# A change to a kernel

A Trainium2 kernel in Tile for eight cores. Each change is traced through the code before it is run; then its result is given, and at the end why.

## The inputs

From the reference program:

~~~python
kernel_name = 'mk_seq_preln_d1_jaxref_r4_848234'
_drawn_inputs = setup_float32
def setup_float32(seed: int=0):
    np.random.seed(seed)
    _w = jnp.asarray
    def _L0_attn_setup():
        import jax, jax.numpy as jnp
        import numpy as np
        N_EMBD = 256
        N_HEAD = 16
        HEAD_DIM = N_EMBD // N_HEAD
        LATENT_DIM = N_EMBD // 2
        B, T = (4, 512)
        key = jax.random.key(0)
        ks = jax.random.split(key, 5)
        def init(k, fan_in, fan_out):
            bound = 1.0 / np.sqrt(fan_in)
            return jax.random.uniform(k, (fan_in, fan_out), jnp.float32, -bound, bound)
        return {'x': jax.random.normal(ks[0], (B, T, N_EMBD), jnp.float32), 'Wc_down': init(ks[1], N_EMBD, LATENT_DIM), 'Wq_up': init(ks[2], LATENT_DIM, N_EMBD), 'Wkv_up': init(ks[3], LATENT_DIM, 2 * HEAD_DIM), 'Wc_proj': init(ks[4], N_EMBD, N_EMBD)}
    _L0_attn_in = _L0_attn_setup()
    def _L0_ffn_setup():
        import jax, jax.numpy as jnp
        import numpy as np
        B, S, N_EMBD = (4, 1024, 256)
        HIDDEN = 4 * N_EMBD
        M_BITS_FC = 3
        M_BITS_PROJ = 3
        BLOCK_K = 32
        def block_quant(v, m_bits, bk):
            *lead, K = v.shape
            vb = v.reshape(*lead, K // bk, bk)
            amax = jnp.max(jnp.abs(vb), axis=-1, keepdims=True)
            tiny = jnp.asarray(2.0 ** (-126), v.dtype)
            e = jnp.floor(jnp.log2(jnp.maximum(amax, tiny)))
            scale = jnp.exp2(e - m_bits)
            q = jnp.round(vb / scale) * scale
            q = vb + jax.lax.stop_gradient(q - vb)
            return q.reshape(v.shape)
        def lowprec_linear(x, w, b, m_bits, bk):
            xq = block_quant(x, m_bits, bk)
            wq = block_quant(w, m_bits, bk)
            return jnp.einsum('bsk,nk->bsn', xq, wq) + b
        key = jax.random.key(0)
        k0, k1, k2 = jax.random.split(key, 3)
        x = jax.random.normal(k0, (B, S, N_EMBD), jnp.float32)
        w_fc = jax.random.normal(k1, (HIDDEN, N_EMBD), jnp.float32) * (1.0 / np.sqrt(N_EMBD))
        b_fc = jnp.zeros((HIDDEN,), jnp.float32)
        w_proj = jax.random.normal(k2, (N_EMBD, HIDDEN), jnp.float32) * (1.0 / np.sqrt(HIDDEN))
        b_proj = jnp.zeros((N_EMBD,), jnp.float32)
        return {'x': x, 'w_fc': w_fc, 'b_fc': b_fc, 'w_proj': w_proj, 'b_proj': b_proj}
    _L0_ffn_in = _L0_ffn_setup()
    _d = {'L0_attn_x': _L0_attn_in['x'], 'L0_attn_Wc_down': _L0_attn_in['Wc_down'], 'L0_attn_Wq_up': _L0_attn_in['Wq_up'], 'L0_attn_Wkv_up': _L0_attn_in['Wkv_up'], 'L0_attn_Wc_proj': _L0_attn_in['Wc_proj'], 'L0_ffn_w_fc': _L0_ffn_in['w_fc'], 'L0_ffn_b_fc': _L0_ffn_in['b_fc'], 'L0_ffn_w_proj': _L0_ffn_in['w_proj'], 'L0_ffn_b_proj': _L0_ffn_in['b_proj']}
    _x0 = _d['L0_attn_x']
    _d['L0_attn_x'] = jax.random.normal(jax.random.fold_in(jax.random.key(0), 1), (8, 1024, 256), dtype=_x0.dtype)
    del _x0
    return _d
def setup_float32(seed=0):
    import zlib
    import numpy as np
    out = dict(_drawn_inputs(seed))
    spreads = {'L0_ffn_b_fc': (0.0, 0.1), 'L0_ffn_b_proj': (0.0, 0.1)}
    factors = {}
    for name, (base, spread) in spreads.items():
        noise = np.random.default_rng([zlib.crc32(name.encode()), seed]).standard_normal(out[name].shape)
        drawn = base * np.exp(spread * noise) if base else spread * noise
        out[name] = jnp.asarray(drawn.astype(out[name].dtype))
    for name, factor in factors.items():
        out[name] = (out[name] * factor).astype(out[name].dtype)
    return out
def setup_inputs():
    return {k: jnp.asarray(v).astype(jnp.bfloat16) for k, v in setup_float32(0).items()}
~~~

## The kernel

This version passes the check below. Lines that stand in the diff are not repeated here, as marked.

~~~python
from concourse import mybir
from concourse.masks import make_identity
F32 = mybir.dt.float32
BF = mybir.dt.bfloat16
I32 = mybir.dt.int32
ACT = mybir.ActivationFunctionType
ALU = mybir.AluOpType
AX = mybir.AxisListType
T = 1024
C = 256
NT = 8
# ... lines 12 to 18 stand in the diff
    x = ins["L0_attn_x"][0]
    wc, wq, wkv, wp = (ins["L0_attn_" + n] for n in ("Wc_down", "Wq_up", "Wkv_up", "Wc_proj"))
    wfc, bfc, wpr, bpr = (ins["L0_ffn_" + n] for n in ("w_fc", "b_fc", "w_proj", "b_proj"))
    out = outs[0]
# ... lines 23 to 29 stand in the diff
    ):
        x_sb = cst.tile([128, NT, C], BF, name="x_sb")
        xr = x.rearrange("(i p) c -> p i c", p=128)
        nc.sync.dma_start(out=x_sb[:, 0:1], in_=xr[:, 0:1])
        wc_sb = cst.tile([128, 2, 128], BF, name="wc_sb")
        nc.scalar.dma_start(out=wc_sb[:], in_=wc[:, :].rearrange("(k p) l -> p k l", p=128))
        wq_sb = cst.tile([128, 256], BF, name="wq_sb")
        nc.scalar.dma_start(out=wq_sb[:], in_=wq[:, :])
        wkv_sb = cst.tile([128, 32], BF, name="wkv_sb")
# ... lines 39 to 99 stand in the diff
                              in1=cm.rearrange("p (h b) -> p h b", b=4).unsqueeze(2).to_broadcast([128, nh, 32, 4]), op=ALU.add)
# ... lines 101 to 173 stand in the diff
            i, j, half = ch
            p = pp.tile([128, 2, 4, 128], BF, name="p")
            S.activation(p[:].rearrange("p g a t -> p (g a t)"), sp[:].rearrange("p g n -> p (g n)"), ACT.Exp, scale=0.25)
            if j == i:
                pf = p[:].rearrange("p g a t -> p (g a) t")
# ... lines 179 to 322 stand in the diff
            while n < len(chunks) or bg or avq:
                if n < len(chunks):
# ... lines 325 to 343 stand in the diff
~~~

## The check

Each version is built for the chip and then run in the instruction-level simulator with its race detector on. The run must end, and the outputs must be finite and agree with the reference within bounds. A version can fail by a data race, a semaphore race, a deadlock, NaN or inf, wrong values, a read of memory that it has not written, or a refusal by the build. The simulator fills memory that was never written with NaN and refuses most reads of bytes that still belong to an earlier tile. Tile gives a tile its slot at its first write; tiles of one tag take their slots in the order in which the code first writes them, while other ready work may be reordered; a deadlock over slots is found when the kernel is built.

## Change 1, to the kernel above

~~~diff
--- before.py
+++ after.py
@@ -12,7 +12,8 @@
 H = 16
 HID = 1024
 def input_shard_spec():
-    return {"L0_attn_x": (("core_a", "core_b", "hbm"), None, None)}
+    ax = ("core_a", "core_b", "hbm")
+    return {"L0_attn_x": (ax, None, None), "L0_ffn_w_fc": (ax, None), "L0_ffn_w_proj": (None, ax)}
 def kernel(tc, ins, outs):
     nc = tc.nc
     V, S, G, PE = nc.vector, nc.scalar, nc.gpsimd, nc.tensor
@@ -23,7 +24,7 @@
     with (
         tc.sbuf_pool(name="const", bufs=1) as cst,
         tc.sbuf_pool(name="work", bufs=2) as wk,
-        tc.sbuf_pool(name="prob", bufs=6) as pp,
+        tc.sbuf_pool(name="prob", bufs=10) as pp,
         tc.psum_pool(name="big", bufs=2) as psb,
         tc.psum_pool(name="avp", bufs=1) as psa,
         tc.psum_pool(name="misc", bufs=3) as psm,
@@ -39,61 +40,53 @@
         nc.sync.dma_start(out=wkv_sb[:], in_=wkv[:, :])
         nc.sync.dma_start(out=x_sb[:, 1:4], in_=xr[:, 1:4])
         nc.sync.dma_start(out=x_sb[:, 4:8], in_=xr[:, 4:8])
+        ws_sb = cst.tile([128, 512], BF, name="ws_sb")
+        nc.sync.dma_start(out=ws_sb[:, 0:256], in_=wfc[:, :])
+        nc.sync.dma_start(out=ws_sb[:, 256:512].rearrange("p (n k) -> p n k", n=2), in_=wpr[:, :].rearrange("(n p) k -> p n k", p=128))
         wp_sb = cst.tile([128, 2, 256], BF, name="wp_sb")
-        nc.scalar.dma_start(out=wp_sb[:], in_=wp[:, :].rearrange("(k p) c -> p k c", p=128))
-        wfc_sb = cst.tile([128, 8, 256], BF, name="wfc_sb")
-        nc.sync.dma_start(out=wfc_sb[:], in_=wfc[:, :].rearrange("(n p) k -> p n k", p=128))
-        wpr_sb = cst.tile([128, 2, 1024], BF, name="wpr_sb")
-        nc.sync.dma_start(out=wpr_sb[:], in_=wpr[:, :].rearrange("(n p) k -> p n k", p=128))
-        bfc_sb = cst.tile([1, HID], BF, name="bfc_sb")
-        nc.scalar.dma_start(out=bfc_sb[:], in_=bfc[:].unsqueeze(0))
+        nc.sync.dma_start(out=wp_sb[:], in_=wp[:, :].rearrange("(k p) c -> p k c", p=128))
+        bfc_sb = cst.tile([33, 512], BF, name="bfc_sb")
+        V.memset(bfc_sb[:], 0.0)
         bpr_sb = cst.tile([128, C], BF, name="bpr_sb")
-        nc.scalar.dma_start(out=bpr_sb[:], in_=bpr[:].unsqueeze(0).to_broadcast([128, C]))
+        nc.sync.dma_start(out=bfc_sb[0:1], in_=bfc[0:512].unsqueeze(0))
+        nc.sync.dma_start(out=bfc_sb[32:33], in_=bfc[512:1024].unsqueeze(0))
+        nc.sync.dma_start(out=bpr_sb[:], in_=bpr[:].unsqueeze(0).to_broadcast([128, C]))
         idn = cst.tile([128, 128], BF, name="idn")
         make_identity(nc, idn[:])
-        prm = cst.tile([128, 32, 4], BF, name="prm")
-        V.tensor_copy(prm[:], idn[:].rearrange("p (b k) -> p k b", b=4))
-        ones = cst.tile([1, 128], BF, name="ones")
-        V.memset(ones[:], 1.0)
-        sel = cst.tile([1, 4, 32], BF, name="sel")
-        V.memset(sel[:], 0.0)
-        V.memset(sel[:, :, 16:17], 1.0)
         wq_pad = cst.tile([128, 16, 32], BF, name="wq_pad")
         V.memset(wq_pad[:], 0.0)
-        V.tensor_copy(wq_pad[:, :, 0:16], wq_sb[:].rearrange("p (h d) -> p h d", d=16))
         wk_pad = cst.tile([128, 4, 32], BF, name="wk_pad")
         V.memset(wk_pad[:], 0.0)
-        V.tensor_copy(wk_pad[:, :, 0:16], wkv_sb[:, 0:16].unsqueeze(1).to_broadcast([128, 4, 16]))
+        ones = cst.tile([33, 128], BF, name="ones")
+        V.memset(ones[:], 1.0)
+        prm = cst.tile([128, 32, 4], BF, name="prm")
+        bfc_p = cst.tile([33, 4, 32, 4], BF, name="bfc_p")
         qT = cst.tile([128, NT, 4, 128], BF, name="qT")
         kT = cst.tile([128, NT, 128], BF, name="kT")
         v_ext = cst.tile([128, NT, 17], BF, name="v_ext")
         V.memset(v_ext[:, :, 16:17], 1.0)
         latT = cst.tile([128, NT, 128], BF, name="latT")
+        rcs = cst.tile([128, NT, H], F32, name="rcs")
+        st1 = cst.tile([128, NT, 6], F32, name="st1")
+        mv1 = cst.tile([128, NT, 2], F32, name="mv1")
+        rs1 = cst.tile([128, NT], F32, name="rs1")
         obuf = cst.tile([128, NT, C], BF, name="obuf")
         every = cst.tile([128, 8, NT, C], BF, name="every")
-        def rstd_of(mv, n, tag):
-            v = wk.tile([128, n], F32, name=f"v{tag}")
-            V.tensor_scalar(v[:], mv[:, :, 1], 1e-5, None, op0=ALU.add)
-            sh = wk.tile([128, n], I32, name=f"sh{tag}")
-            V.tensor_scalar(sh[:], v[:].bitcast(I32), 1, None, op0=ALU.logical_shift_right)
-            y0 = wk.tile([128, n], I32, name=f"y0{tag}")
-            V.tensor_scalar(y0[:], sh[:], -1.0, float(0x5F3759DF), op0=ALU.mult, op1=ALU.add)
-            w = y0[:].bitcast(F32)
-            for it, c in enumerate((3.0, 12.0, 768.0)):
-                t = wk.tile([128, n], F32, name=f"t{it}{tag}")
-                V.tensor_tensor(out=t[:], in0=w, in1=w, op=ALU.mult)
-                V.tensor_tensor(out=t[:], in0=t[:], in1=v[:], op=ALU.mult)
-                w2 = wk.tile([128, n], F32, name=f"w{it}{tag}")
-                V.scalar_tensor_tensor(out=w2[:], in0=t[:], scalar=c, in1=w, op0=ALU.subtract, op1=ALU.mult)
-                w = w2[:]
-            r = wk.tile([128, n], F32, name=f"r{tag}")
-            V.tensor_scalar(r[:], w, -1.0 / 8192.0, None, op0=ALU.mult)
-            return r
+        wsh = cst.tile([128, 512], BF, name="wsh")
+        wall = cst.tile([128, 8, 512], BF, name="wall")
+        mhalf = cst.tile([128, 2], F32, name="mhalf")
+        G.memset(mhalf[:], -0.5)
+        def rstd(r, var, n):
+            ve = wk.tile([128, n], F32, name="ve", padded_shape=[128, 2])
+            G.tensor_scalar(ve[:], var, 1e-5, None, op0=ALU.add)
+            G.tensor_tensor(out=r, in0=ve[:], in1=mhalf[:, 0:n], op=ALU.pow)
         def magic(am, n, tag):
             e = wk.tile([128, n], I32, name=f"e{tag}")
             V.tensor_scalar(e[:], am.bitcast(I32), 0x7F800000, None, op0=ALU.bitwise_and)
+            yield 0.12
             cm = wk.tile([128, n], BF, name=f"cm{tag}")
             V.tensor_scalar(cm[:], e[:].bitcast(F32), 2.0 ** -126, 24.0, op0=ALU.max, op1=ALU.mult)
+            yield 0.12
             return cm
         def q_z(eng, z, v, cm, nh):
             eng.tensor_tensor(out=z.rearrange("p (h k b) -> p h k b", k=32, b=4), in0=v.rearrange("p (h b k) -> p h k b", b=4, k=32),
@@ -101,73 +94,91 @@
         def q_sub(eng, z, cm, nh):
             zv = z.rearrange("p (h k b) -> p h k b", k=32, b=4)
             eng.tensor_tensor(out=zv, in0=zv, in1=cm.rearrange("p (h b) -> p h b", b=4).unsqueeze(2).to_broadcast([128, nh, 32, 4]), op=ALU.subtract)
-        def ln1(i):
-            st = wk.tile([128, 6], F32, name="st1")
-            V.bn_stats(out=st[:], in_=x_sb[:, i])
-            mv = wk.tile([128, 1, 2], F32, name="mv1")
-            V.bn_aggr(out=mv[:, 0], in_=st[:])
-            r = rstd_of(mv, 1, "l1")
-            xn = wk.tile([128, C], BF, name="xn", bufs=4)
-            V.tensor_scalar(xn[:], x_sb[:, i], mv[:, 0, 0:1], r[:], op0=ALU.subtract, op1=ALU.mult)
-            return xn
-        def qkv(i, lat, cp):
-            xn = ln1(i)
-            yield 3 * lat
-            tp = psm.tile([128, 2, 128], BF, name="tp", tag="m")
+        def qkv(i0, n, first=False):
+            for i in range(i0, i0 + n):
+                V.bn_stats(out=st1[:, i], in_=x_sb[:, i])
+                yield 0.34
+            for i in range(i0, i0 + n):
+                V.bn_aggr(out=mv1[:, i], in_=st1[:, i])
+                yield 0.1
+            rstd(rs1[:, i0:i0 + n], mv1[:, i0:i0 + n, 1], n)
+            yield 1
+            xn = wk.tile([128, n, C], BF, name="xn", padded_shape=[128, 2, C])
+            for i in range(i0, i0 + n):
+                V.tensor_scalar(xn[:, i - i0], x_sb[:, i], mv1[:, i, 0:1], rs1[:, i:i + 1], op0=ALU.subtract, op1=ALU.mult)
+                yield 0.26
+            yield 1
+            tp = psm.tile([128, 2, n, 128], BF, name="tp", tag="m", padded_shape=[128, 2, 4, 128])
+            for i in range(n):
+                for k in range(2):
+                    PE.transpose(tp[:, k, i], xn[:, i, k * 128:(k + 1) * 128], idn[:])
+            yield 1
+            xnT = wk.tile([128, 2, n, 128], BF, name="xnT", padded_shape=[128, 2, 2, 128])
+            V.tensor_copy(xnT[:], tp[:])
+            yield 0.2 * n
+            yield 1
+            lp = psm.tile([128, n, 128], F32, name="lp", tag="m", padded_shape=[128, 4, 128])
             for k in range(2):
-                PE.transpose(tp[:, k], xn[:, k * 128:(k + 1) * 128], idn[:])
-            xnT = wk.tile([128, 2, 128], BF, name="xnT")
-            V.tensor_copy(xnT[:], tp[:])
-            yield lat
-            lp = psm.tile([128, 128], F32, name="lp", tag="m")
-            for k in range(2):
-                PE.matmul(lp[:], lhsT=wc_sb[:, k], rhs=xnT[:, k], start=(k == 0), stop=(k == 1))
-            V.tensor_copy(latT[:, i], lp[:])
-            yield lat
+                PE.matmul(lp[:].rearrange("p n t -> p (n t)"), lhsT=wc_sb[:, k], rhs=xnT[:, k].rearrange("p n t -> p (n t)"), start=(k == 0), stop=(k == 1))
+            yield 1
+            V.tensor_copy(latT[:, i0:i0 + n], lp[:])
+            yield 0.2 * n
+            yield 1
             kp = psm.tile([128, 512], F32, name="kp", tag="m")
-            PE.matmul(kp[:, 0:128], lhsT=wk_pad[:].rearrange("p g d -> p (g d)"), rhs=latT[:, i], start=True, stop=False, skip_group_check=True)
-            PE.matmul(kp[:, 0:128], lhsT=sel[:].rearrange("p g d -> p (g d)"), rhs=ones[:], start=False, stop=True, skip_group_check=True)
-            PE.matmul(kp[:, 128:144], lhsT=latT[:, i], rhs=wkv_sb[:, 16:32], start=False, stop=True, skip_group_check=True)
-            qp = psm.tile([128, 4, 128], F32, name="qp", tag="m")
-            for a in range(4):
-                PE.matmul(qp[:, a], lhsT=wq_pad[:, 4 * a:4 * a + 4].rearrange("p g d -> p (g d)"), rhs=latT[:, i], start=True, stop=True)
-            cp(kT[:, i], kp[:, 0:128])
-            V.tensor_copy(v_ext[:, i, 0:16], kp[:, 128:144])
-            cp(qT[:, i], qp[:])
-        w1T = cst.tile([128, 2, HID], BF, name="w1T")
-        w2T = cst.tile([128, 8, C], BF, name="w2T")
-        bfc_p = cst.tile([1, 8, 32, 4], BF, name="bfc_p")
-        def quant_weights():
+            lat = latT[:, i0:i0 + n].rearrange("p n t -> p (n t)")
+            PE.matmul(kp[:, 0:n * 128], lhsT=wk_pad[:].rearrange("p g d -> p (g d)"), rhs=lat, start=True, stop=True, skip_group_check=True)
+            if first:
+                qp = psm.tile([128, 4, 128], F32, name="qp", tag="m")
+                for a in range(4):
+                    PE.matmul(qp[:, a], lhsT=wq_pad[:, 4 * a:4 * a + 4].rearrange("p g d -> p (g d)"), rhs=latT[:, i0], start=True, stop=True)
+            for i in range(i0, i0 + n):
+                PE.matmul(kp[:, 256 + 16 * (i - i0):272 + 16 * (i - i0)], lhsT=latT[:, i], rhs=wkv_sb[:, 16:32], start=False, stop=True, skip_group_check=True)
+            yield 1
+            V.tensor_copy(kT[:, i0:i0 + n], kp[:, 0:n * 128].rearrange("p (n t) -> p n t", n=n))
+            yield 0.2 * n
+            if first:
+                S.copy(qT[:, i0, 0:2], qp[:, 0:2])
+                V.tensor_copy(qT[:, i0, 2:4], qp[:, 2:4])
+                yield 0.35
+            V.tensor_copy(v_ext[:, i0:i0 + n, 0:16], kp[:, 256:256 + 16 * n].rearrange("p (n d) -> p n d", d=16))
+            yield 0.1
+            if first:
+                return
+            for i in range(i0, i0 + n):
+                qp = psm.tile([128, 4, 128], F32, name="qp", tag="m")
+                for a in range(4):
+                    PE.matmul(qp[:, a], lhsT=wq_pad[:, 4 * a:4 * a + 4].rearrange("p g d -> p (g d)"), rhs=latT[:, i], start=True, stop=True)
+                yield 1
+                V.tensor_copy(qT[:, i], qp[:])
+                yield 0.6
+        def weights():
+            V.tensor_copy(prm[:], idn[:].rearrange("p (b k) -> p k b", b=4))
+            yield 0.2
+            am = wk.tile([128, 16], F32, name="wam")
+            V.tensor_reduce(am[:], ws_sb[:].rearrange("p (b k) -> p b k", k=32), axis=AX.X, op=ALU.max, apply_absolute_value=True)
+            yield 0.6
+            cm = yield from magic(am[:], 16, "w")
+            z = wk.tile([128, 512], BF, name="wz")
+            q_z(G, z[:], ws_sb[:], cm[:], 4)
+            yield 2
+            q_sub(V, z[:], cm[:], 4)
+            yield 0.4
+            yield 1
+            ps = psm.tile([128, 4, 128], BF, name="wps", tag="m", padded_shape=[128, 8, 128])
+            for k in range(4):
+                PE.transpose(ps[:, k], z[:, k * 128:(k + 1) * 128], prm[:].rearrange("p k b -> p (k b)") if k < 2 else idn[:])
+            yield 1
+            V.tensor_copy(wsh[:], ps[:].rearrange("p k n -> p (k n)"))
+            yield 0.35
+            cc.remote_dma_broadcast_einops(wall[:], wsh[:], remote_sem=cc.sems[8], repeat="R p f -> S p R f")
+            cc.wait_inc(cc.sems[8], 16, acquire=[wall[:]])
             G.tensor_copy(bfc_p[:], bfc_sb[:].rearrange("p (h b k) -> p h k b", b=4, k=32))
-            w1f = wfc_sb[:].rearrange("p n k -> p (n k)")
-            w2f = wpr_sb[:].rearrange("p n k -> p (n k)")
-            for part in range(4):
-                w = (w1f if part < 2 else w2f)[:, (part % 2) * 1024:(part % 2 + 1) * 1024]
-                am = wk.tile([128, 32], F32, name="wam")
-                V.tensor_reduce(am[:], w.rearrange("p (b k) -> p b k", k=32), axis=AX.X, op=ALU.max, apply_absolute_value=True)
-                cm = magic(am[:], 32, "w")
-                z = wk.tile([128, 1024], BF, name="wz")
-                q_z(G, z[:], w, cm[:], 8)
-                yield 3
-                q_sub(V, z[:], cm[:], 8)
-                yield 2
-                ps = psm.tile([128, 8, 128], BF, name="wps", tag="m")
-                if part < 2:
-                    for r in range(4):
-                        for k in range(2):
-                            PE.transpose(ps[:, r * 2 + k], z[:, r * 256 + k * 128:r * 256 + (k + 1) * 128], prm[:].rearrange("p k b -> p (k b)"))
-                    V.tensor_copy(w1T[:, :, part * 512:(part + 1) * 512].rearrange("p k (r n) -> p r k n", n=128), ps[:].rearrange("p (r k) n -> p r k n", k=2))
-                else:
-                    for r in range(8):
-                        PE.transpose(ps[:, r], z[:, r * 128:(r + 1) * 128], idn[:])
-                    V.tensor_copy(w2T[:, :, (part - 2) * 128:(part - 1) * 128], ps[:])
-                yield 1
         def scores(ch):
             i, j, half = ch
             sp = psb.tile([128, 2, 512], F32, name="sp", tag="b")
             for gb in range(2):
                 g = 2 * half + gb
-                PE.matmul(sp[:, gb], lhsT=kT[32 * g:32 * g + 17, j], rhs=qT[32 * g:32 * g + 17, i], start=True, stop=True,
+                PE.matmul(sp[:, gb], lhsT=kT[32 * g:32 * g + 32, j], rhs=qT[32 * g:32 * g + 32, i], start=True, stop=True,
                           tile_position=(32 * g, 0))
             return sp
         def expo(ch, sp):
@@ -179,144 +190,231 @@
                 G.affine_select(out=pf, in_=pf, pattern=[[0, 8], [1, 128]], compare_op=ALU.is_ge, fill=0.0, base=0, channel_multiplier=-1)
             return p
         x1bs, xqTs = {}, {}
-        def mid(i, av):
-            rc = wk.tile([128, H], F32, name="rc")
-            V.reciprocal(rc[:], av[:, :, 16])
+        def norm(i, av):
+            V.reciprocal(rcs[:, i], av[:, :, 16])
             y = wk.tile([128, H, 16], BF, name="y")
-            V.tensor_tensor(out=y[:], in0=av[:, :, 0:16], in1=rc[:].unsqueeze(2).to_broadcast([128, H, 16]), op=ALU.mult)
+            V.tensor_tensor(out=y[:], in0=av[:, :, 0:16], in1=rcs[:, i].unsqueeze(2).to_broadcast([128, H, 16]), op=ALU.mult)
+            return y
+        def mid(i, y):
+            fast = i == NT - 1
             yf = y[:].rearrange("p h d -> p (h d)")
             yield 1
-            tp = psm.tile([128, 2, 128], BF, name="tpy", tag="m")
+            tp = psm.tile([128, 2, 128], BF, name="tpy", tag="m", padded_shape=[128, 8, 128])
             for k in range(2):
                 PE.transpose(tp[:, k], yf[:, k * 128:(k + 1) * 128], idn[:])
+            yield 1
             yT = wk.tile([128, 2, 128], BF, name="yT")
             V.tensor_copy(yT[:], tp[:])
-            yield 1
-            op = psm.tile([128, C], F32, name="op", tag="m")
+            yield 0.2
+            yield 1
+            op = psm.tile([128, C], F32, name="op", tag="m", padded_shape=[128, 512])
             for k in range(2):
                 PE.matmul(op[:], lhsT=yT[:, k], rhs=wp_sb[:, k], start=(k == 0), stop=(k == 1))
+            yield 1
             x1 = wk.tile([128, C], F32, name="x1")
             V.tensor_tensor(out=x1[:], in0=op[:], in1=x_sb[:, i], op=ALU.add)
+            yield 0.34
+            st = wk.tile([128, 6], F32, name="st2")
+            V.bn_stats(out=st[:], in_=x1[:])
+            yield 0.34
+            mv = wk.tile([128, 2], F32, name="mv2")
+            V.bn_aggr(out=mv[:], in_=st[:])
+            r = wk.tile([128, 1], F32, name="r2")
+            rstd(r[:], mv[:, 1:2], 1)
             x1b = wk.tile([128, C], F32, name="x1b", bufs=8)
             G.tensor_tensor(out=x1b[:], in0=x1[:], in1=bpr_sb[:], op=ALU.add)
             x1bs[i] = x1b
-            st = wk.tile([128, 6], F32, name="st2")
-            V.bn_stats(out=st[:], in_=x1[:])
-            mv = wk.tile([128, 1, 2], F32, name="mv2")
-            V.bn_aggr(out=mv[:, 0], in_=st[:])
-            r = rstd_of(mv, 1, "l2")
+            yield 0.1
+            yield 1
             xc = wk.tile([128, C], F32, name="xc")
-            V.tensor_scalar(xc[:], x1[:], mv[:, 0, 0:1], r[:], op0=ALU.subtract, op1=ALU.mult)
+            V.tensor_scalar(xc[:], x1[:], mv[:, 0:1], r[:], op0=ALU.subtract, op1=ALU.mult)
+            yield 0.26
             am = wk.tile([128, 8], F32, name="am1")
             V.tensor_reduce(am[:], xc[:].rearrange("p (b k) -> p b k", k=32), axis=AX.X, op=ALU.max, apply_absolute_value=True)
-            cm = magic(am[:], 8, "x")
+            yield 0.34
+            cm = yield from magic(am[:], 8, "x")
             z = wk.tile([128, C], BF, name="zx")
-            q_z(G, z[:], xc[:], cm[:], 2)
+            q_z(V if fast else G, z[:], xc[:], cm[:], 2)
+            yield 0.34 if fast else 1
             q_sub(V, z[:], cm[:], 2)
-            yield 7
-            ps = psm.tile([128, 2, 128], BF, name="xqp", tag="m")
+            yield 0.25
+            yield 1
+            ps = psm.tile([128, 2, 128], BF, name="xqp", tag="m", padded_shape=[128, 8, 128])
             for k in range(2):
                 PE.transpose(ps[:, k], z[:, k * 128:(k + 1) * 128], idn[:])
+            yield 1
             xqT = wk.tile([128, 2, 128], BF, name="xqT", bufs=8)
             V.tensor_copy(xqT[:], ps[:])
+            yield 0.2
             xqTs[i] = xqT
         def ffn1(i):
             hp = psb.tile([128, 2, 512], F32, name="hp", tag="b")
             bf = bfc_p[:].rearrange("p h k b -> p (h k b)")
             for nh in range(2):
-                PE.matmul(hp[:, nh], lhsT=ones[:], rhs=bf[:, nh * 512:(nh + 1) * 512], start=True, stop=False)
+                PE.matmul(hp[:, nh], lhsT=ones[32 * nh:32 * nh + 1], rhs=bf[32 * nh:32 * nh + 1], start=True, stop=False, tile_position=(32 * nh, 0))
+            for nh in range(2):
                 for k in range(2):
-                    PE.matmul(hp[:, nh], lhsT=xqTs[i][:, k], rhs=w1T[:, k, nh * 512:(nh + 1) * 512], start=False, stop=(k == 1))
+                    PE.matmul(hp[:, nh], lhsT=xqTs[i][:, k], rhs=wall[:, nh * 4:(nh + 1) * 4, k * 128:(k + 1) * 128], start=False, stop=(k == 1))
             return hp
         def gelu(i, hp):
-            hs = wk.tile([128, HID], F32, name="hs", bufs=3)
-            S.activation(hs[:], hp[:].rearrange("p a n -> p (a n)"), ACT.Gelu)
+            hs = wk.tile([128, HID], F32, name="hs", bufs=6)
+            for nh in range(2 if i == NT - 1 else 1):
+                w = slice(nh * 512, nh * 512 + 512) if i == NT - 1 else slice(0, HID)
+                S.activation(hs[:, w], hp[:].rearrange("p a n -> p (a n)")[:, w], ACT.Gelu)
             return hs
-        def ffn2(i, hs):
-            hv = hs[:].rearrange("p (h k b) -> p h b k", k=32, b=4)
-            am = wk.tile([128, 32], F32, name="am2")
-            V.tensor_reduce(am[:].rearrange("p (h b) -> p h b", b=4), hv, axis=AX.X, op=ALU.max, apply_absolute_value=True)
-            cm = magic(am[:], 32, "h")
-            z = wk.tile([128, HID], BF, name="zh")
-            cb = cm[:].rearrange("p (h b) -> p h b", b=4).unsqueeze(2).to_broadcast([128, 8, 32, 4])
-            zv = z[:].rearrange("p (h k b) -> p h k b", k=32, b=4)
-            G.tensor_tensor(out=zv, in0=hs[:].rearrange("p (h k b) -> p h k b", k=32, b=4), in1=cb, op=ALU.add)
-            V.tensor_tensor(out=zv, in0=zv, in1=cb, op=ALU.subtract)
-            yield 6
-            ps = psm.tile([128, 8, 128], BF, name="hqp", tag="m")
-            for b in range(8):
-                PE.transpose(ps[:, b], z[:, b * 128:(b + 1) * 128], idn[:])
-            hqT = wk.tile([128, 8, 128], BF, name="hqT")
-            V.tensor_copy(hqT[:], ps[:])
-            yield 2
-            fp = psm.tile([128, C], F32, name="fp", tag="m")
-            for n in range(8):
-                PE.matmul(fp[:], lhsT=hqT[:, n], rhs=w2T[:, n], start=(n == 0), stop=(n == 7))
-            V.tensor_tensor(out=obuf[:, i], in0=fp[:], in1=x1bs[i][:], op=ALU.add)
+        def store(i):
             cc.remote_dma_broadcast_einops(every[:, :, i], obuf[:, i], remote_sem=cc.sems[i], repeat="R p f -> S p R f")
             cc.wait_inc(cc.sems[i], 16, acquire=[every[:, :, i]])
             nc.sync.dma_start(out=out[:, i * 128:(i + 1) * 128, :].rearrange("r p c -> p r c"), in_=every[:, :, i])
+        def hv(t, w):
+            return t[:, w].rearrange("p (h k b) -> p h k b", k=32, b=4)
+        def ffn2(i, hs):
+            parts = 2 if i == NT - 1 else 1
+            n = HID // parts
+            nh = n // 128
+            yield 1
+            am = wk.tile([128, 32], F32, name="am2")
+            z = wk.tile([128, HID], BF, name="zh")
+            hqT = wk.tile([128, 8, 128], BF, name="hqT")
+            fp = None
+            cbs = []
+            for q in range(parts):
+                w = slice(q * n, (q + 1) * n)
+                a = am[:, q * 4 * nh:(q + 1) * 4 * nh]
+                V.tensor_reduce(a.rearrange("p (h b) -> p h b", b=4), hv(hs, w).rearrange("p h k b -> p h b k"), axis=AX.X, op=ALU.max, apply_absolute_value=True)
+                yield 1.13 / parts
+                cm = yield from magic(a, 4 * nh, "h")
+                cb = cm[:].rearrange("p (h b) -> p h b", b=4).unsqueeze(2).to_broadcast([128, nh, 32, 4])
+                cbs.append(cb)
+                zeng = V if (parts == 2 and q == 0) else G
+                zeng.tensor_tensor(out=hv(z, w), in0=hv(hs, w), in1=cb, op=ALU.add)
+                yield 0.6 if zeng is V else 0.0
+                if parts == 2 and q == 0:
+                    V.tensor_tensor(out=hv(z, w), in0=hv(z, w), in1=cb, op=ALU.subtract)
+                    yield 0.34
+            if parts == 1:
+                yield 4
+            for q in range(parts):
+                w = slice(q * n, (q + 1) * n)
+                if not (parts == 2 and q == 0):
+                    V.tensor_tensor(out=hv(z, w), in0=hv(z, w), in1=cbs[q], op=ALU.subtract)
+                    yield 0.6 / parts
+                    yield 1
+                ps = psm.tile([128, nh, 128], BF, name="hqp", tag="m", padded_shape=[128, 8, 128])
+                for b in range(nh):
+                    PE.transpose(ps[:, b], z[:, q * n + b * 128:q * n + (b + 1) * 128], idn[:])
+                yield 1
+                if parts == 2:
+                    S.copy(hqT[:, q * nh:(q + 1) * nh], ps[:])
+                else:
+                    V.tensor_copy(hqT[:, q * nh:(q + 1) * nh], ps[:])
+                    yield 0.6
+                yield 1
+                if q == 0:
+                    fp = psm.tile([128, C], F32, name="fp", tag="m", padded_shape=[128, 512])
+                for m in range(q * nh, (q + 1) * nh):
+                    PE.matmul(fp[:], lhsT=hqT[:, m], rhs=wall[:, m, 256:512], start=(m == 0), stop=(m == 7))
+                    if parts == 1 and m == 3:
+                        yield 1
+            yield 1
+            V.tensor_tensor(out=obuf[:, i], in0=fp[:], in1=x1bs[i][:], op=ALU.add)
+            yield 0.34
+            store(i)
         chunks = []
         for i in range(NT):
             ex = [("e", i, j, h) for j in [i] + list(range(i)) for h in range(2)]
             if i == 6:
-                ex = ex[:8] + [("g", k) for k in range(5)] + ex[8:]
+                ex = ex[:12] + [("g", k) for k in range(6)] + ex[12:]
             chunks += ex
-        chunks += [("g", 5), ("g", 6), ("g", 7)]
+        chunks += [("g", 6), ("g", 7)]
+        first_slot = {}
+        for n, ch in enumerate(chunks):
+            if ch[0] == "e":
+                first_slot.setdefault(ch[1], n)
         with (
-            tc.collective(replica_groups=[list(range(8))], shared_outs=[every[:]], sems=8) as cc,
-            tc.manual_schedule(engines={mybir.EngineType.PE, mybir.EngineType.Activation}),
+            tc.collective(replica_groups=[list(range(8))], shared_outs=[every[:], wall[:]], sems=9) as cc,
+            tc.manual_schedule(engines={mybir.EngineType.PE, mybir.EngineType.Activation, mybir.EngineType.DVE}),
         ):
-            def drain(g):
-                for _ in g:
-                    pass
-            drain(qkv(0, 1, S.copy))
-            drain(qkv(1, 1, S.copy))
+            BUDGET, LA = 0.95, 2
             bg = []
             gens = {}
-            def start(key, wake, g):
+            t = -40
+            psums, avn, avs = {}, {}, {}
+            avq = []
+            av_free = [True]
+            def start(key, prio, wake, g):
                 gens[key] = g
-                bg.append([wake, g])
+                bg.append([prio, wake, g])
+                bg.sort(key=lambda e: e[0])
+            def step(e):
+                try:
+                    r = next(e[2])
+                except StopIteration:
+                    bg.remove(e)
+                    return 0.0
+                if isinstance(r, int):
+                    e[1] = t + r
+                    return 0.0
+                return r
             def force(key):
-                g = gens[key]
                 for e in list(bg):
-                    if e[1] is g:
-                        drain(g)
-                        bg.remove(e)
-            for i in range(2, NT):
-                start(i, max(0, i * (i - 1) - 2), qkv(i, 1, V.tensor_copy))
-            start("w", 6, quant_weights())
-            psums, avs, pend = {}, {}, {}
+                    if e[2] is gens[key]:
+                        while e in bg:
+                            step(e)
+            def run_bg():
+                used = 0.0
+                while used < BUDGET:
+                    awake = [e for e in bg if e[1] <= t]
+                    if not awake:
+                        return
+                    for e in awake:
+                        if e[1] <= t and e in bg:
+                            used += step(e)
             def emit_pe(n):
                 ch = chunks[n]
-                if ch[0] == "e" and ch[1] > 1:
-                    force(ch[1])
-                if ch[0] == "g":
+                if ch[0] == "e":
+                    i = ch[1]
+                    force((0, 1, 2, 2, 4, 4, 6, 6)[i])
+                    psums[n] = scores(ch[1:])
+                else:
                     force("w")
-                psums[n] = scores(ch[1:]) if ch[0] == "e" else ffn1(ch[1])
+                    psums[n] = ffn1(ch[1])
             def emit_av(ch, p):
                 i, j, half = ch
-                if (j, half) == (i, 0):
+                if i not in avs:
                     avs[i] = psa.tile([128, H, 17], F32, name="av")
+                    avn[i] = 0
+                    av_free[0] = False
                 av = avs[i]
-                last = (j, half) == ((i - 1 if i else 0), 1)
+                first, last = avn[i] == 0, avn[i] == 2 * i + 1
+                avn[i] += 1
                 for gb in range(2):
                     for a in range(4):
                         h = 4 * a + 2 * half + gb
-                        PE.matmul(av[:, h], lhsT=p[:, gb, a], rhs=v_ext[:, j], start=((j, half, gb, a) == (i, 0, 0, 0)), stop=last, skip_group_check=True)
+                        PE.matmul(av[:, h], lhsT=p[:, gb, a], rhs=v_ext[:, j], start=(first and gb == 0 and a == 0), stop=last, skip_group_check=True)
                 if last:
-                    bg.append([t + 1, mid(i, av)])
-            LA = 2
+                    start(f"m{i}", 1, t + 1, mid(i, norm(i, av)))
+                    av_free[0] = True
+            def run_av():
+                k = 0
+                while k < len(avq):
+                    ready, ch, p = avq[k]
+                    i = ch[0]
+                    if ready <= t and (i == 0 or avn.get(i - 1, 0) == 2 * i):
+                        avq.pop(k)
+                        emit_av(ch, p)
+                    else:
+                        k += 1
+            start(0, 0, t, qkv(0, 1, True))
+            V.tensor_copy(wq_pad[:, :, 0:16], wq_sb[:].rearrange("p (h d) -> p h d", d=16))
+            V.tensor_copy(wk_pad[:, :, 0:16], wkv_sb[:, 0:16].unsqueeze(1).to_broadcast([128, 4, 16]))
+            force(0)
             t = 0
-            avq = []
-            need = {}
-            def run_bg():
-                for e in list(bg):
-                    if e[0] <= t:
-                        try:
-                            e[0] = t + next(e[1])
-                        except StopIteration:
-                            bg.remove(e)
+            start(1, 0, t - 6, qkv(1, 1, True))
+            start(2, 2, 0, qkv(2, 2))
+            start("w", 4, 4, weights())
+            start(4, 3, first_slot[4] - 14, qkv(4, 2))
+            start(6, 3, first_slot[6] - 18, qkv(6, 2))
             for n in range(LA):
                 emit_pe(n)
             n = 0
@@ -325,19 +423,17 @@
                     ch = chunks[n]
                     if ch[0] == "e":
                         p = expo(ch[1:], psums.pop(n))
-                        avq.append((t + (2 if ch[1] == ch[2] else 0), ch[1:], p))
+                        avq.append((t + (3 if ch[1] == ch[2] else 0), ch[1:], p))
                     else:
-                        bg.append([t, ffn2(ch[1], gelu(ch[1], psums.pop(n)))])
+                        start(f"f{ch[1]}", 5, t, ffn2(ch[1], gelu(ch[1], psums.pop(n))))
                     if n + LA < len(chunks):
                         nx = chunks[n + LA]
                         while nx[0] == "g" and nx[1] not in xqTs:
-                            while avq:
-                                emit_av(*avq.pop(0)[1:])
                             t += 1
+                            run_av()
                             run_bg()
                         emit_pe(n + LA)
                     n += 1
-                while avq and avq[0][0] <= t:
-                    emit_av(*avq.pop(0)[1:])
+                run_av()
                 run_bg()
                 t += 1
~~~

### Trace

1. The diff, hunk by hunk.
   - Input spec: w_fc is split on rows (128x256 per core), w_proj on columns (256x128).
   - Pools: `prob` goes from 6 to 10 slots; `work` stays `bufs=2`, `misc` stays 3 PSUM banks.
   - Constants: new `ws_sb`, `wsh`, `wall`, `bfc_sb` [33,512], `ones` [33,128], `mhalf`, `rcs`, `st1`/`mv1`/`rs1`; `sel` goes.
   - `rstd` uses a GpSimd pow; `magic` becomes a generator with yields.
   - `qkv` takes one or two tiles, and its PSUM tiles of tag "m" now live across yields.
   - `weights` quantizes one shard and broadcasts it on `sems[8]`.
   - `scores` contracts 32 rows instead of 17.
   - `mid`, `ffn1`, `gelu`, `ffn2`: more yields; `hs` gets 6 slots; the last tile runs in two parts.
   - Chunk order: i=6 emits 12 "e", six "g", two "e".
   - `manual_schedule` now also names `mybir.EngineType.DVE`; the driver has priorities and `BUDGET` 0.95.

2. Shards. Does `wall` hold the weights that `ffn1` and `ffn2` read? `wsh` holds four 128-column blocks: k=0,1 are the w_fc transposes, k=2,3 the w_proj ones. `wall[:, nh*4:(nh+1)*4, k*128:(k+1)*128]` gives hidden units in core order, 512 columns. `wall[:, m, 256:512]` gives hidden block m against 256 outputs. `cc.wait_inc(cc.sems[8], 16, acquire=[wall[:]])` stands before both readers. The indices agree.

3. Bias. Rows 0 and 32 of `bfc_sb` are loaded after a memset; `bfc_p` is its permuted copy, and `ones` is filled on 33 partitions. The two K=1 matmuls sit at row tiles 0 and 32 and write different banks, `hp[:, 0]` and `hp[:, 1]`. The Trainium skill warns of different row tiles in one bank; here the banks differ.

4. `scores` with 32 rows: `wq_pad` and `wk_pad` are zero in columns 16..31, so rows 16..31 of `qT` and `kT` are written zeros. In `kp` the first matmul starts on columns 0:n*128; the v matmuls use `start=False` on 256 and up. The skill's PSUM page says a `first_mm` clears the bits of the whole bank, so these overwrite. Values hold.

5. PSUM: 2x2 banks, 1, and 3 make 8. The m-tag padded shapes are 2 KiB. Space is unchanged.

6. Scheduling. With DVE in `manual_schedule`, DVE executes in code order, as PE and Activation did. A DVE first write of a tile whose slot is freed only by a later DVE instruction would then never start. Question: does any `work` tag with two slots have a third tile written before the first's last reader? The candidates are tiles held across yields, among them `cm`, `z`, `hqT`. The old `ffn2` wrote `cm` and made its last read (the subtract) with no yield between. The new one writes `cm` inside `magic`, then runs the G add, then `yield 4`, then subtracts on V. That span has to be counted.

7. Chunk indices. i=0..5 give 2+4+6+8+10+12 = 42 chunks. i=6 takes 42..53, g0..g5 take 54..59, e takes 60 and 61. Without stalls t equals n. `mid(5)` starts after chunk 41, its longest path is some ten steps, so `xqTs[5]` exists by t=57 when g5 is looked ahead to. So f0..f5 start at t=54..59, one per step, all of priority 5 and in start order in `bg`.

8. `run_bg` by hand. Each awake generator gets one step per pass; passes stop once `used` reaches 0.95.
   - t=54: f0 takes `yield 1`, wakes at 55.
   - t=55: f0 reduces (1.13); f1 takes `yield 1`. The budget is gone after one pass.
   - t=56: f0 writes `e` (0.12); f1 reduces; f2 takes `yield 1`.
   - t=57: f0 writes `cm` number 0; f1 writes `e`; f2 reduces.
   - t=58: f0 issues the G add, `yield 0.0`; f1 writes `cm` number 1; f2 writes `e`; f3 reduces.
   - t=59: f0 takes `yield 4`, wakes at 63; f1 issues its G add; f2 writes `cm` number 2; f4 reduces.
   - t=60, 61: f3, then f4, write their `cm`; f5 follows within t=61.
   - t=63: f0 resumes with `V.tensor_tensor(out=hv(z, w), in0=hv(z, w), in1=cbs[q], op=ALU.subtract)`, the last reader of `cm` number 0. f1's comes at t=64.

9. Slots. `cm = wk.tile([128, n], BF, name=f"cm{tag}")` has tag "h" and no `bufs`, so the pool's 2. At t=59, `cm` number 2 is written by DVE while both slots belong to numbers 0 and 1. Number 0 is released by a DVE subtract emitted at t=63, number 1 by one at t=64. Both lie behind the blocked write in the DVE's fixed order. DVE waits on itself.

10. Could a different schedule spare it? If DVE were reordered, the subtract of f0, which needs only the G add, could go ahead; the fixed order forbids that. If stalls shifted T, all six "g" chunks would still be consecutive entries, and a pause between two of them would need an `xqTs` gap, which the m5 timing rules out. Even three consecutive starts suffice.

11. Other cycles of the same kind. `zh` also has 2 slots: number 4's G add needs the transposes of number 2 at t=67. Those stand on PE behind f1's `fp` matmuls, which need f1's `hqT` copy of t=66, behind the DVE subtract of number 4 at t=65. `hqT` with two slots and tag "m" with three add a further cycle at t=67 and 68, where six tiles of that tag are first written.

12. Remaining places. `store` keeps one semaphore per tile with a wait of 16. `rstd` reads written `mv` entries; whether GpSimd takes pow the Trainium skill does not say. Neither makes an earlier sure fault.

13. Forecast: the values and semaphores hold up, but `cm` of tag "h" is rotated through two slots while its reader stands later on the same in-order engine. That cycle is there on every schedule and is met when the slots are allotted at build, so a deadlock is expected.

Verdict before the run: it deadlocks (chance of passing: 7 in 100).

### Result

The version deadlocked.

~~~text
concourse.bass_interp.DeadlockException: Deadlock detected!
Tile cmh_1405 (needed by I-1406, InstTensorScalarPtr from kernel.py::88) is waiting for a slot of tag 'cmh' (without tag= or offset=, a tile's tag is its name) of pool 'work' (bufs=2); all of that tag's slots are held by cmh_1377, cmh_1391.
If the tiles on a line above must be live at the same time, raise bufs= for their tag or give some of them another tag.
Core 0, ins I-1408, InstTensorScalarPtr from kernel.py::85 deadlocked waiting for instruction I-1406, InstTensorScalarPtr from kernel.py::88 to start in instruction I-1408
Core 0, ins I-1412, InstTensorReduce from kernel.py::284 deadlocked waiting for instruction I-1408, InstTensorScalarPtr from kernel.py::85 to start in instruction I-1412
Core 0, ins I-1426, InstTensorTensor from kernel.py::290 deadlocked waiting for instruction I-1406, InstTensorScalarPtr from kernel.py::88 to complete in instruction I-1426
Core 0, ins I-1428, InstTensorScalarPtr from kernel.py::88 deadlocked waiting for instruction I-1408, InstTensorScalarPtr from kernel.py::85 to complete in instruction I-1428
Core 0, ins I-1428, InstTensorScalarPtr from kernel.py::88 deadlocked waiting for instruction I-1412, InstTensorReduce from kernel.py::284 to start in instruction I-1428
Core 0, ins I-1428, InstTensorScalarPtr from kernel.py::88 deadlocked waiting for instruction I-1406, InstTensorScalarPtr from kernel.py::88 to start in instruction I-1428
Core 0, ins I-1430, InstTensorScalarPtr from kernel.py::85 deadlocked waiting for instruction I-1412, InstTensorReduce from kernel.py::284 to complete in instruction I-1430
Core 0, ins I-1430, InstTensorScalarPtr from kernel.py::85 deadlocked waiting for instruction I-1428, InstTensorScalarPtr from kernel.py::88 to start in instruction I-1430
Core 0, ins I-1430, InstTensorScalarPtr from kernel.py::85 deadlocked waiting for instruction I-1408, InstTensorScalarPtr from kernel.py::85 to start in instruction I-1430
[cut]
~~~

## Trying a fix

Step 9 holds: the message's cmh_1405, written by I-1406 at line 88, is its cm number 2; cmh_1377 and cmh_1391 are numbers 0 and 1. Step 11 holds for `zh`, `hqT` and tag "m": more SBUF slots cannot cure the PSUM part, so here admission is limited as well.

~~~diff
--- before.py
+++ after.py
@@ -85,5 +85,5 @@
             V.tensor_scalar(e[:], am.bitcast(I32), 0x7F800000, None, op0=ALU.bitwise_and)
             yield 0.12
-            cm = wk.tile([128, n], BF, name=f"cm{tag}")
+            cm = wk.tile([128, n], BF, name=f"cm{tag}", bufs=8)
             V.tensor_scalar(cm[:], e[:].bitcast(F32), 2.0 ** -126, 24.0, op0=ALU.max, op1=ALU.mult)
             yield 0.12
@@ -267,4 +267,5 @@
             cc.wait_inc(cc.sems[i], 16, acquire=[every[:, :, i]])
             nc.sync.dma_start(out=out[:, i * 128:(i + 1) * 128, :].rearrange("r p c -> p r c"), in_=every[:, :, i])
+        held = set()
         def hv(t, w):
             return t[:, w].rearrange("p (h k b) -> p h k b", k=32, b=4)
@@ -275,5 +276,5 @@
             yield 1
             am = wk.tile([128, 32], F32, name="am2")
-            z = wk.tile([128, HID], BF, name="zh")
+            z = wk.tile([128, HID], BF, name="zh", bufs=8)
             hqT = wk.tile([128, 8, 128], BF, name="hqT")
             fp = None
@@ -301,4 +302,7 @@
                     yield 0.6 / parts
                     yield 1
+                while q == 0 and len(held) == 2:
+                    yield 1
+                held.add(i)
                 ps = psm.tile([128, nh, 128], BF, name="hqp", tag="m", padded_shape=[128, 8, 128])
                 for b in range(nh):
@@ -319,4 +323,5 @@
             yield 1
             V.tensor_tensor(out=obuf[:, i], in0=fp[:], in1=x1bs[i][:], op=ALU.add)
+            held.discard(i)
             yield 0.34
             store(i)
~~~

Six `cm` and `zh` tiles now fit eight slots. Two admitted `ffn2` generators hold at most two `hqT` tiles and two banks of tag "m"; `mid(6)` adds one. The last tile may hold two banks, but every `mid` has ended by then, so three suffice. Eight `zh` tiles add 12 KiB per partition, which should fit. No forced generator waits at the gate. Values, the GpSimd pow and the collective have not yet run, and are the remaining risk. Chance of passing: 80 in 100.

The patched version passed the check.

The run confirms that the build and the simulator accept the patched version, which was not run on a chip. Extra slots on `cm` remove the wait of DVE on itself, those on `zh` remove the cycle of step 11 over that tag, and by the count above the `held` gate removes the part over `hqT` and tag "m" by limiting admission. No run tests the gate alone. It gives up overlap among more than two generators from transposes to final add. Spacing the "g" entries in `chunks` is another place to limit admission, and no run tries it.

## Why change 1 failed

The deciding rule is that a tile's first write on an engine in fixed order must not wait for a release that stands behind it on that engine, or that depends on an instruction behind it there. The slot side comes from the message, the order side from `mybir.EngineType.DVE` in `tc.manual_schedule`. Before the change only PE and Activation were named there, and `ffn2` wrote and subtracted `cm` with no yield between.

On a chip. The build stops while the instructions are being ordered, so no program exists and nothing reaches a chip.

The trace in hindsight. The forecast was right. Steps 8 and 9 decided it, and both hold on a recount.

Step 7's "some ten steps" holds when counted in steps of t: `mid(5)` has eight waits of one among its yields, so it runs from t=42 to t=50, before the look-ahead at t=57.

Step 11's further cycles over `zh`, `hqT` and tag "m" recount as real, but no run shows them, because the build stops first. The patched version gives `zh` eight slots and admits two generators to the part that holds `hqT` and tag "m", so it passes without isolating them. Step 12's doubt over GpSimd pow is settled for the simulator by the patched version, which keeps it.

To carry over. When an engine runs in a fixed order and a generator yields between a tile's write and its last read on that engine, count how many generators write that tag before the first one's last read, and compare with the tag's slots.
